# Adds to each batch its product with a token-selected matrix

A Trainium2 kernel in raw Bass, and a series of changes to it. Each change is traced through the code, then its result is given.

For each of 8 batches the SP queue reads a token, clamps it to a table index, and loads that 512 by 512 matrix of `T` and the batch of `x` into one of two buffer slots, four row tiles each; three of batch 0's four `x` tiles are loaded from ScalarE's queue instead. TensorE transposes each row tile of `T` into one of two `turned` PSUM banks, and ScalarE, VectorE and GpSimd split `T` and `x` into high and low fp32r parts and scaled differences. TensorE accumulates two products per tile, `same` and `diff`, and VectorE combines them with the residual `x` into `out_sb`, which SP stores. The first two and last two batches are unrolled, and a `Fori` over pairs covers the four between. Order between engines comes from explicit semaphores, most of whose counts grow by tile, load or store.

## The reference

~~~python
import numpy as np
import jax
import jax.numpy as jnp
def _softmax(x, axis=-1):
    return jax.nn.softmax(x, axis=axis)
def _gelu(x):
    return jax.nn.gelu(x, approximate=True)
def _silu(x):
    return jax.nn.silu(x)
def _sigmoid(x):
    return jax.nn.sigmoid(x)
def _layernorm(x, axis=-1, eps=1e-05):
    m = jnp.mean(x, axis=axis, keepdims=True)
    v = jnp.var(x, axis=axis, keepdims=True)
    return (x - m) / jnp.sqrt(v + eps)
def _scatter_add(tgt, idx, src, axis=0):
    return tgt.at[idx].add(src)
def _segment_sum(src, seg, n):
    return jax.ops.segment_sum(src, seg, n)
kernel_name = 'mk_cond_resid_d1_seqx_r2_a8e0ed'
def setup_inputs(seed: int=0):
    np.random.seed(seed)
    _w = jnp.asarray
    def _rec_inputs():
        import jax
        import jax.numpy as jnp
        _rk = jax.random.key(seed)
        x = -0.0001546 + 1 * jax.random.normal(jax.random.fold_in(_rk, 1), (8, 512, 512), jnp.float32)
        _lenS = 512 - jax.random.randint(jax.random.fold_in(_rk, 7), (8,), 0, max(1, 512 // 4) + 1, jnp.int32)
        _lenS2 = 512 - jax.random.randint(jax.random.fold_in(_rk, 8), (8,), 0, max(1, 512 // 4) + 1, jnp.int32)
        itok_B_1_98 = jax.random.randint(jax.random.fold_in(_rk, 11), (8,), 1, 99, jnp.int32)
        return (x, itok_B_1_98)
    x, itok_B_1_98 = _rec_inputs()
    def _L0_cond_setup():
        import jax, jax.numpy as jnp
        import numpy as np
        B = 128
        D = 512
        K = 100
        key = jax.random.key(seed)
        kx, kt, ks = jax.random.split(key, 3)
        x = jax.random.normal(kx, (B, D, D), dtype=jnp.float32)
        T = jax.random.normal(kt, (K, D, D), dtype=jnp.float32)
        fwd_steps = jax.random.randint(ks, (B,), 1, K + 1, dtype=jnp.int64)
        return {'x': x, 'fwd_steps': fwd_steps, 'T': T}
    _L0_cond_all = _L0_cond_setup()
    _L0_cond_in = {k: v for k, v in _L0_cond_all.items() if k in ('T',)}
    del _L0_cond_all
    return {'x': x, 'itok_B_1_98': itok_B_1_98, 'L0_cond_T': _L0_cond_in['T']}
def reference(x, itok_B_1_98, L0_cond_T):
    import jax
    import jax.numpy as jnp
    def _L0_cond_ref(x, fwd_steps, T):
        import jax, jax.numpy as jnp
        import numpy as np
        B = 128
        D = 512
        K = 100
        Tb = T[fwd_steps - 1]
        return jnp.einsum('bij,bjk->bik', Tb, x)
    x = x + _L0_cond_ref(x, itok_B_1_98, L0_cond_T)
    return x
_drawn_inputs = setup_inputs
def setup_inputs(seed=0):
    import zlib
    import numpy as np
    out = dict(_drawn_inputs(seed))
    spreads = {}
    factors = {}
    for name, (base, spread) in spreads.items():
        noise = np.random.default_rng([zlib.crc32(name.encode()), seed]).standard_normal(out[name].shape)
        drawn = base * np.exp(spread * noise) if base else spread * noise
        out[name] = jnp.asarray(drawn.astype(out[name].dtype))
    for name, factor in factors.items():
        out[name] = (out[name] * factor).astype(out[name].dtype)
    return out
~~~

## The kernel

This version passes the check below.

~~~python
import concourse.bass as bass
from concourse import mybir
from contextlib import ExitStack
def cond_resid(nc, x, itok, T, out):
    fp32 = mybir.dt.float32
    fp32r = mybir.dt.float32r
    ALU = mybir.AluOpType
    COPY = mybir.ActivationFunctionType.Copy
    B, D, _ = x.shape
    K = T.shape[0]
    P = 128
    N = D // P
    S = 2
    AHEAD = 2
    RADIX = 4096.0
    LEAN = 1.0 - 0.5 / RADIX
    WARM, REWARM = 10, 1
    x_rows = x.rearrange("b (n p) k -> b p n k", p=P)
    out_rows = out.rearrange("b (n p) k -> b p n k", p=P)
    T_rows = T.rearrange("t (n p) j -> t p n j", p=P)
    itok_row = itok.rearrange("(a b) -> a b", a=1)
    ctx = ExitStack()
    with ctx:
        sb = lambda name, shape, dt: ctx.enter_context(nc.sbuf_tensor(name, shape, dt))
        ps = lambda name, shape: ctx.enter_context(nc.psum_tensor(name, shape, fp32))
        sem = lambda name: ctx.enter_context(nc.semaphore(name))
        x_sb = [sb(f"x_sb{s}", [P, N, D], fp32) for s in range(S)]
        T_sb = [sb(f"T_sb{s}", [P, N, D], fp32) for s in range(S)]
        xH = [sb(f"xH{s}", [P, N, D], fp32r) for s in range(S)]
        xL = [sb(f"xL{s}", [P, N, D], fp32r) for s in range(S)]
        xD = [sb(f"xD{s}", [P, N, D], fp32r) for s in range(S)]
        TH = [sb(f"TH{n}", [P, N, P], fp32r) for n in range(N)]
        TH_r = [sb(f"TH_r{n}", [P, N, P], fp32r) for n in range(N)]
        TL = [sb(f"TL{n}", [P, N, P], fp32r) for n in range(N)]
        TD_r = [sb(f"TD_r{n}", [P, N, P], fp32r) for n in range(N)]
        rest = [sb(f"rest{i}", [P, D], fp32) for i in range(2)]
        out_sb = [sb(f"out_sb{n}", [P, D], fp32) for n in range(N)]
        eye = sb("eye", [P, P], fp32)
        turned = [ps(f"turned{i}", [P, N, P]) for i in range(AHEAD)]
        same = [ps(f"same{i}", [P, D]) for i in range(2)]
        diff = [ps(f"diff{i}", [P, D]) for i in range(2)]
        xH_copy = [ps(f"xH_copy{i}", [P, D]) for i in range(2)]
        eye_step = sem("eye_step")
        x_loaded = [[sem(f"x_loaded{s}_{n}") for n in range(N)] for s in range(S)]
        first_T_loaded = [sem(f"first_T_loaded{n}") for n in range(N)]
        T_loaded = [sem(f"T_loaded{s}") for s in range(S)]
        T_turned = sem("T_turned")
        TH_ready = sem("TH_ready")
        TL_ready = sem("TL_ready")
        TD_ready = sem("TD_ready")
        xH_ready = sem("xH_ready")
        xH_copied = sem("xH_copied")
        first_xL_ready = [sem(f"first_xL_ready{n}") for n in range(N)]
        xL_ready = sem("xL_ready")
        xD_ready = sem("xD_ready")
        same_ready = sem("same_ready")
        diff_ready = sem("diff_ready")
        rest_ready = sem("rest_ready")
        sum_ready = sem("sum_ready")
        stored = [sem(f"stored{n}") for n in range(N)]
        block = ctx.enter_context(nc.Block())
        def batches(eng, step):
            for s in range(S):
                step(s, s, True, False)
            with eng.Fori(1, B // S - 1) as pair:
                for s in range(S):
                    step(pair * S + s, s, False, False)
            for s in range(S):
                step(B - S + s, s, False, s == S - 1)
        def of(rows, b):
            return rows[b] if isinstance(b, int) else rows[bass.ds(b, 1)].rearrange("a p n k -> (a p) n k")
        def parts_of_tile(last, n):
            h = 2 if last and n == N - 1 else 1
            return [slice(i * D // h, (i + 1) * D // h) for i in range(h)]
        def load_x(eng, b, s, n):
            eng.dma_start(x_sb[s][:, n], of(x_rows, b)[:, n]).then_inc(x_loaded[s][n], 16)
        @block.sync
        def _(sp):
            def matrix(b):
                t = sp.value_load(itok_row[0:1, bass.ds(b, 1)]) - 1
                t = t + (t < 0) * K
                t = t * (t > 0)
                t = t + (t > K - 1) * (K - 1 - t)
                return sp.snap(t, min_val=0, max_val=K - 1)
            t = matrix(0)
            for n in range(N):
                sp.dma_start(T_sb[0][:, n], of(T_rows, t)[:, n]).then_inc(first_T_loaded[n], 16)
                if n == 0:
                    load_x(sp, 0, 0, N - 1)
            for n in range(N):
                load_x(sp, 1, 1, n)
            sp.dma_start(T_sb[1][:], of(T_rows, matrix(1))).then_inc(T_loaded[1], 16)
            def step(b, s, first, last):
                for n in range(N):
                    for h, k in enumerate(parts_of_tile(last, n)):
                        sp.wait_ge(sum_ready, b * N + n + 1 + h)
                        sp.dma_start(of(out_rows, b)[:, n, k], out_sb[n][:, k]).then_inc(stored[n], 16)
                    if isinstance(b, int) and b >= B - S:
                        continue
                    load_x(sp, b + S, s, n)
                    if n == 1:
                        t = matrix(b + S)
                        sp.wait_ge(T_turned, (b + 1) * N)
                        sp.dma_start(T_sb[s][:], of(T_rows, t)).then_inc(T_loaded[s], 16)
            batches(sp, step)
            for n in range(N):
                sp.wait_ge(stored[n], 16 * (B - 1 + len(parts_of_tile(True, n))))
        @block.scalar
        def _(act):
            def cut_x(b, s, n):
                act.wait_ge(x_loaded[s][n], (b - s) * (16 // S) + 16)
                nc.scalar.activation(xH[s][:, n], x_sb[s][:, n], COPY, scale=LEAN).then_inc(xH_ready, 1)
            def cut_T(t, n):
                act.wait_ge(T_turned, t + 1)
                nc.scalar.activation(TH_r[n][:], turned[n % AHEAD][:], COPY, scale=LEAN / RADIX)
                nc.scalar.activation(TH[n][:], turned[n % AHEAD][:], COPY, scale=LEAN).then_inc(TH_ready, 1)
            def copy_xH(b, s, n, bank_used):
                act.wait_ge(xH_ready, b * N + n + 1)
                if bank_used:
                    act.wait_ge(xD_ready, b * N + n - 1)
                nc.scalar.activation(xH_copy[n % 2][:], xH[s][:, n].bitcast(fp32), COPY).then_inc(xH_copied, 1)
            for n in range(N - 1):
                load_x(act, 0, 0, n)
            for n in range(N - 1):
                cut_x(0, 0, n)
            cut_T(0, 0)
            cut_x(0, 0, N - 1)
            cut_T(1, 1)
            def step(b, s, first, last):
                for n in range(N):
                    if not last:
                        if n == 0 and not (first and s == 0):
                            act.wait_ge(diff_ready, b * N)
                        cut_x(b + 1, (s + 1) % S, n)
                    if not (last and n + AHEAD >= N):
                        cut_T(b * N + n + AHEAD, (n + AHEAD) % N)
                    if not last:
                        copy_xH(b + 1, (s + 1) % S, n, not (first and s == 0 and n < 2))
            batches(act, step)
        @block.gpsimd
        def _(pool):
            nc.gpsimd.memset(eye[:], 0.0).then_inc(eye_step, 1)
            pool.wait_ge(eye_step, 1)
            nc.gpsimd.affine_select(out=eye[:], in_=eye[:], compare_op=ALU.not_equal, fill=1.0,
                                    base=0, pattern=[[-1, P]], channel_multiplier=1).then_inc(eye_step, 1)
            def cut_x(b, s, n, done):
                pool.wait_ge(xH_ready, b * N + n + 1)
                nc.gpsimd.tensor_tensor(xL[s][:, n], x_sb[s][:, n], xH[s][:, n].bitcast(fp32), ALU.subtract
                                        ).then_inc(done, 1)
            def cut_T(t, n):
                pool.wait_ge(TL_ready, t + 1)
                nc.gpsimd.tensor_tensor(TD_r[n][:], TH_r[n][:].bitcast(fp32), TL[n][:].bitcast(fp32), ALU.subtract
                                        ).then_inc(TD_ready, 1)
            for n in range(0, N, 2):
                cut_x(0, 0, n, first_xL_ready[n])
            for n in range(AHEAD):
                cut_T(n, n)
            def step(b, s, first, last):
                for n in range(N):
                    if not last:
                        cut_x(b + 1, (s + 1) % S, n, xL_ready)
                    if not (last and n + AHEAD >= N):
                        cut_T(b * N + n + AHEAD, (n + AHEAD) % N)
            batches(pool, step)
        @block.vector
        def _(dve):
            def first_xL(n):
                dve.wait_ge(xH_ready, n + 1)
                nc.vector.tensor_tensor(xL[0][:, n], x_sb[0][:, n], xH[0][:, n].bitcast(fp32), ALU.subtract
                                        ).then_inc(first_xL_ready[n], 1)
            def first_xD(n):
                dve.wait_ge(first_xL_ready[n], 1)
                nc.vector.scalar_tensor_tensor(xD[0][:, n], xL[0][:, n].bitcast(fp32), -RADIX,
                                               xH[0][:, n].bitcast(fp32), ALU.mult, ALU.add).then_inc(xD_ready, 1)
            def cut_x(b, s, n):
                dve.wait_ge(xL_ready, (b - 1) * N + n + 1)
                dve.wait_ge(xH_copied, (b - 1) * N + n + 1)
                nc.vector.scalar_tensor_tensor(xD[s][:, n], xL[s][:, n].bitcast(fp32), -RADIX, xH_copy[n % 2][:],
                                               ALU.mult, ALU.add).then_inc(xD_ready, 1)
            def cut_T(t, n):
                dve.wait_ge(TH_ready, t + 1)
                nc.vector.tensor_tensor(TL[n][:], turned[n % AHEAD][:], TH[n][:].bitcast(fp32), ALU.subtract
                                        ).then_inc(TL_ready, 1)
            def sum_up(b, s, n, first, last):
                i = n % 2
                dve.wait_ge(diff_ready, b * N + n + 1)
                nc.vector.tensor_tensor(rest[i][:], x_sb[s][:, n], diff[i][:], ALU.subtract).then_inc(rest_ready, 1)
                if not (first and s == 0):
                    dve.wait_ge(stored[n], 16 * b)
                dve.wait_ge(same_ready, b * N + n + 1)
                dve.wait_ge(rest_ready, b * N + n + 1)
                for k in parts_of_tile(last, n):
                    nc.vector.scalar_tensor_tensor(out_sb[n][:, k], same[i][:, k], RADIX + 1.0, rest[i][:, k],
                                                   ALU.mult, ALU.add).then_inc(sum_ready, 1)
            first_xL(1)
            first_xD(1)
            first_xD(0)
            first_xD(2)
            cut_T(0, 0)
            first_xL(3)
            cut_T(1, 1)
            first_xD(3)
            def step(b, s, first, last):
                for n in range(N):
                    if not (last and n + AHEAD >= N):
                        cut_T(b * N + n + AHEAD, (n + AHEAD) % N)
                    if not last:
                        cut_x(b + 1, (s + 1) % S, n)
                    sum_up(b, s, n, first, last)
            batches(dve, step)
        @block.tensor
        def _(pe):
            def warm_up(times):
                for _ in range(times):
                    nc.tensor.matmul(diff[1][:, 0:P], eye[:], eye[:], start=True, stop=True)
            def turn(s, n):
                for j in range(N):
                    done = nc.tensor.transpose(turned[n % AHEAD][:, j], T_sb[s][:, n, j * P:(j + 1) * P], eye[:])
                done.then_inc(T_turned, 1)
            def turn_ahead(b, s, n, first, last):
                m, ahead_s = (n + AHEAD) % N, s if n + AHEAD < N else (s + 1) % S
                if last and n + AHEAD >= N:
                    return
                pe.wait_ge(TL_ready, b * N + n + 1)
                if first and s == 0 and n + AHEAD < N:
                    pe.wait_ge(first_T_loaded[m], 16)
                elif m == 0:
                    pe.wait_ge(T_loaded[ahead_s], (b + 1 - ahead_s) * (16 // S) + 16 * ahead_s)
                turn(ahead_s, m)
            def multiply_same(b, s, n, first):
                pe.wait_ge(TH_ready, b * N + n + 1)
                for j in range(N):
                    if n == 0:
                        pe.wait_ge(xH_ready, b * N + j + 1)
                    nc.tensor.matmul(same[n % 2][:], TH_r[n][:, j], xH[s][:, j], start=(j == 0), stop=False)
                pe.wait_ge(TL_ready, b * N + n + 1)
                for j in range(N):
                    if n == 0 and first and s == 0:
                        pe.wait_ge(first_xL_ready[j], 1)
                    elif n == 0:
                        pe.wait_ge(xL_ready, (b - 1) * N + j + 1)
                    done = nc.tensor.matmul(same[n % 2][:], TL[n][:, j], xL[s][:, j], start=False, stop=(j == N - 1))
                done.then_inc(same_ready, 1)
            def multiply_diff(b, s, n):
                pe.wait_ge(TD_ready, b * N + n + 1)
                for j in range(N):
                    if n == 0:
                        pe.wait_ge(xD_ready, b * N + j + 1)
                    done = nc.tensor.matmul(diff[n % 2][:], TD_r[n][:, j], xD[s][:, j], start=(j == 0),
                                            stop=(j == N - 1))
                done.then_inc(diff_ready, 1)
            pe.wait_ge(eye_step, 2)
            warm_up(WARM)
            for n in range(AHEAD):
                pe.wait_ge(first_T_loaded[n], 16)
                turn(0, n)
                warm_up(REWARM)
            def step(b, s, first, last):
                for n in range(N):
                    if first and s == 0 and n == 0:
                        multiply_same(b, s, n, first)
                        turn_ahead(b, s, n, first, last)
                        multiply_diff(b, s, n)
                        continue
                    turn_ahead(b, s, n, first, last)
                    if not (first and s == 0 and n < 2):
                        pe.wait_ge(sum_ready, b * N + n - 1)
                    if last and n == N - 1:
                        multiply_diff(b, s, n)
                        multiply_same(b, s, n, first)
                    else:
                        multiply_same(b, s, n, first)
                        multiply_diff(b, s, n)
            batches(pe, step)
def kernel(x, itok_B_1_98, L0_cond_T):
    import numpy as np
    import concourse.bacc as bacc
    from concourse.bass_utils import run_bass_kernel_spmd
    nc = bacc.Bacc("TRN2", target_bir_lowering=False, num_devices=1)
    arrays, args = {}, []
    for name, a in (("x", x), ("itok", itok_B_1_98), ("T", L0_cond_T)):
        arrays[name] = np.ascontiguousarray(a)
        args.append(nc.dram_tensor(name, arrays[name].shape, mybir.dt.from_np(arrays[name].dtype),
                                   kind="ExternalInput").ap())
    out = nc.dram_tensor("out", arrays["x"].shape, mybir.dt.float32, kind="ExternalOutput").ap()
    cond_resid(nc, *args, out)
    return run_bass_kernel_spmd(nc, [arrays], core_ids=[0]).results[0]["out"]
~~~

## The check

Each version is built for the chip and then run in the instruction-level simulator with its race detector on. The run must end, and the outputs must be finite and agree with the reference within bounds. A version can fail by a data race (a PSUM bank conflict among them), a semaphore race, a deadlock, NaN or inf, wrong values, a read of memory that it has not written, or a refusal by the build. The simulator fills memory that was never written with NaN and refuses most reads of bytes that still belong to an earlier tile.

## Change 1, to the kernel above

This one passes the check and is taken as given; a later change starts from it.

~~~diff
--- before.py
+++ after.py
@@ -45,6 +45,7 @@
         first_T_loaded = [sem(f"first_T_loaded{n}") for n in range(N)]
         T_loaded = [sem(f"T_loaded{s}") for s in range(S)]
         T_turned = sem("T_turned")
+        TH_r_ready = sem("TH_r_ready")
         TH_ready = sem("TH_ready")
         TL_ready = sem("TL_ready")
         TD_ready = sem("TD_ready")
@@ -112,7 +113,8 @@
                 nc.scalar.activation(xH[s][:, n], x_sb[s][:, n], COPY, scale=LEAN).then_inc(xH_ready, 1)
             def cut_T(t, n):
                 act.wait_ge(T_turned, t + 1)
-                nc.scalar.activation(TH_r[n][:], turned[n % AHEAD][:], COPY, scale=LEAN / RADIX)
+                nc.scalar.activation(TH_r[n][:], turned[n % AHEAD][:], COPY, scale=LEAN / RADIX
+                                     ).then_inc(TH_r_ready, 1)
                 nc.scalar.activation(TH[n][:], turned[n % AHEAD][:], COPY, scale=LEAN).then_inc(TH_ready, 1)
             def copy_xH(b, s, n, bank_used):
                 act.wait_ge(xH_ready, b * N + n + 1)
~~~

## Change 2, on top of change 1

~~~diff
--- before.py
+++ after.py
@@ -45,8 +45,8 @@
         first_T_loaded = [sem(f"first_T_loaded{n}") for n in range(N)]
         T_loaded = [sem(f"T_loaded{s}") for s in range(S)]
         T_turned = sem("T_turned")
+        TH_ready = sem("TH_ready")
         TH_r_ready = sem("TH_r_ready")
-        TH_ready = sem("TH_ready")
         TL_ready = sem("TL_ready")
         TD_ready = sem("TD_ready")
         xH_ready = sem("xH_ready")
@@ -150,6 +150,7 @@
                 nc.gpsimd.tensor_tensor(xL[s][:, n], x_sb[s][:, n], xH[s][:, n].bitcast(fp32), ALU.subtract
                                         ).then_inc(done, 1)
             def cut_T(t, n):
+                pool.wait_ge(TH_r_ready, t + 1)
                 pool.wait_ge(TL_ready, t + 1)
                 nc.gpsimd.tensor_tensor(TD_r[n][:], TH_r[n][:].bitcast(fp32), TL[n][:].bitcast(fp32), ALU.subtract
                                         ).then_inc(TD_ready, 1)
@@ -223,6 +224,7 @@
                 m, ahead_s = (n + AHEAD) % N, s if n + AHEAD < N else (s + 1) % S
                 if last and n + AHEAD >= N:
                     return
+                pe.wait_ge(TH_r_ready, b * N + n + 1)
                 pe.wait_ge(TL_ready, b * N + n + 1)
                 if first and s == 0 and n + AHEAD < N:
                     pe.wait_ge(first_T_loaded[m], 16)
@@ -230,7 +232,7 @@
                     pe.wait_ge(T_loaded[ahead_s], (b + 1 - ahead_s) * (16 // S) + 16 * ahead_s)
                 turn(ahead_s, m)
             def multiply_same(b, s, n, first):
-                pe.wait_ge(TH_ready, b * N + n + 1)
+                pe.wait_ge(TH_r_ready, b * N + n + 1)
                 for j in range(N):
                     if n == 0:
                         pe.wait_ge(xH_ready, b * N + j + 1)
~~~

The change adds waits on `TH_r_ready` in GpSimd's `cut_T` and in `turn_ahead`, and makes `multiply_same` wait on it instead of `TH_ready`. Two things are to be checked: whether `TH_r_ready` reaching `b * N + n + 1` implies that the `TH_r[n]` read by `multiply_same` is complete, and whether each added wait's count is reached without an increment that depends on the waiting engine's later work.

ScalarE's `cut_T` takes tiles 0 and 1 first and then `b * N + n + AHEAD`, so tiles 0 to 31 arrive in order with one `TH_r_ready` increment each, attached to the write of `TH_r[n]` itself. A count of `b * N + n + 1` therefore means that tile `b * N + n` is written. `multiply_same` reads no `TH[n]`, and its other stationary operand, `TL[n]`, keeps the wait `pe.wait_ge(TL_ready, b * N + n + 1)`. The data it reads is complete.

Let `g` be `b * N + n`. The PE turns tile `g` in the prologue or at step `g - 2`, so `TH_r_ready` at `g + 1` depends on no later PE work. In `turn_ahead` the count is also implied by the next line: `TL_ready` at `g + 1` follows `TH_ready` at `g + 1`, incremented by the ACTIVATE issued right after the `TH_r[n]` one.

GpSimd's wait at `t + 1` needs tile `t` turned. The turns of tiles 0 to 2 come before any `multiply_diff`, and that of a later tile `t` follows `multiply_diff` of tile `t - 3`, hence only earlier `TD_ready` increments. The highest wait is 32, and 32 increments exist, so every wait is met.

Verdict: it passes the check.

Result: the version passed the check.

## Change 3, on top of change 2

~~~diff
--- before.py
+++ after.py
@@ -45,8 +45,8 @@
         first_T_loaded = [sem(f"first_T_loaded{n}") for n in range(N)]
         T_loaded = [sem(f"T_loaded{s}") for s in range(S)]
         T_turned = sem("T_turned")
+        TH_r_ready = sem("TH_r_ready")
         TH_ready = sem("TH_ready")
-        TH_r_ready = sem("TH_r_ready")
         TL_ready = sem("TL_ready")
         TD_ready = sem("TD_ready")
         xH_ready = sem("xH_ready")
@@ -150,7 +150,6 @@
                 nc.gpsimd.tensor_tensor(xL[s][:, n], x_sb[s][:, n], xH[s][:, n].bitcast(fp32), ALU.subtract
                                         ).then_inc(done, 1)
             def cut_T(t, n):
-                pool.wait_ge(TH_r_ready, t + 1)
                 pool.wait_ge(TL_ready, t + 1)
                 nc.gpsimd.tensor_tensor(TD_r[n][:], TH_r[n][:].bitcast(fp32), TL[n][:].bitcast(fp32), ALU.subtract
                                         ).then_inc(TD_ready, 1)
@@ -224,7 +223,6 @@
                 m, ahead_s = (n + AHEAD) % N, s if n + AHEAD < N else (s + 1) % S
                 if last and n + AHEAD >= N:
                     return
-                pe.wait_ge(TH_r_ready, b * N + n + 1)
                 pe.wait_ge(TL_ready, b * N + n + 1)
                 if first and s == 0 and n + AHEAD < N:
                     pe.wait_ge(first_T_loaded[m], 16)
~~~

The change removes the `TH_r_ready` waits from GpSimd's `cut_T` and from `turn_ahead`, keeping the one in `multiply_same`, and moves the semaphore's declaration. Two things are to be checked: whether `TL_ready` at `t + 1` implies that the write of `TH_r[n]` is complete when GpSimd reads it, and whether `TL_ready` alone implies that all reads of `turned` are finished before `turn` overwrites it.

GpSimd's `cut_T` now waits only for `TL_ready` at `t + 1`. VectorE attaches that increment to the subtraction that writes `TL[n]`, and issues it after `dve.wait_ge(TH_ready, t + 1)`. `TH_ready` is raised by the ACTIVATE that writes `TH[n]`, and the write of `TH_r[n]` precedes it in ScalarE's queue, which the Trainium skill's page "TensorE: Matmul & The Clock Gate" calls strict FIFO. The chain from the `TH_r[n]` write to GpSimd's read is whole.

Each `turned` buffer is 4 × 128 fp32 values per partition, one 2 KiB bank. A tile there has three readers: the two ScalarE ACTIVATEs and VectorE's subtraction, which starts after both through `TH_ready`. `turn_ahead` at `b * N + n` turns tile `b * N + n + 2` into the bank of tile `b * N + n`, after `TL_ready` at `b * N + n + 1`. That count marks the last of the three reads as complete.

`multiply_same` keeps its wait on `TH_r_ready`, and ScalarE still increments it once for each of 32 tiles against a highest wait of 32. Moving the declaration leaves every wait and increment on the same named semaphore.

Verdict: it passes the check.

Result: the version passed the check.

## Change 4, to the kernel above

~~~diff
--- before.py
+++ after.py
@@ -11,13 +11,17 @@
     P = 128
     N = D // P
     S = 2
+    Q = 32
+    G = P // Q
     AHEAD = 2
+    BY_DVE = N - 1
     RADIX = 4096.0
     LEAN = 1.0 - 0.5 / RADIX
     WARM, REWARM = 10, 1
-    x_rows = x.rearrange("b (n p) k -> b p n k", p=P)
-    out_rows = out.rearrange("b (n p) k -> b p n k", p=P)
-    T_rows = T.rearrange("t (n p) j -> t p n j", p=P)
+    x_rows = x.rearrange("b (p n) k -> b p n k", n=N)
+    out_rows = out.rearrange("b (p n) k -> b p n k", n=N)
+    T_rows = T.rearrange("t (p n) j -> t p n j", n=N)
+    T_cols = T.rearrange("t (m q n) (g c) -> t n g q m c", q=Q, n=N, g=G)
     itok_row = itok.rearrange("(a b) -> a b", a=1)
     ctx = ExitStack()
     with ctx:
~~~

The change regroups rows in `x_rows`, `out_rows` and `T_rows` so that partition `p` holds rows `p * N + n`, and adds `Q`, `G`, `BY_DVE` and `T_cols`, none of which reaches an instruction. Two things are to be checked: whether the `T` columns that `turn` puts on each partition match the `x` rows there in `xH`, and whether `out_sb[n]` rows match the residual rows in `x_sb`.

`T_rows` now gives partition `p` and slot `n` the `T` row `4p + n`, but its columns stay contiguous. `turn` transposes `T_sb[s][:, n, j * P:(j + 1) * P]`, so partition `q` of `turned[n % AHEAD][:, j]` holds column `128j + q`. `TH_r[n]`, `TL[n]` and `TD_r[n]` inherit that layout. `x_rows` now puts row `4q + j` on partition `q` of `x_sb[s][:, j]`, and `xH`, `xL` and `xD` inherit this one.

The matmul of `TH_r[n][:, j]` with `xH[s][:, j]` contracts over `q`, so it multiplies column `128j + q` by row `4q + j`. These indices agree only where `127j = 3q`: at `j = 0, q = 0` and at `j = 3, q = 127`. The other 510 of 512 terms pair the wrong row. The matmuls for `TL` and `TD_r` do the same, and `T_cols`, which is unused, alters nothing.

On the output side, `out_sb[n]` partition `p` holds row `4p + n`, as do `x_sb[s][:, n]` and `out_rows`. The residual lands correctly, but the product added to it is `T` times a row-permuted `x`, so the output is wrong.

Verdict: it gives wrong values.

Result: the version gave wrong values.

~~~text
output 0 (8, 512, 512): relative error 1.410e+00 (under 2e-2 is asked for); farthest at (5, 256, 377): -78.8660888671875 for 83.04478454589844
~~~
